# A change to a kernel

A Trainium2 kernel in raw Bass. Each change is traced through the code before it is run; then its result is given, and at the end why.

## The inputs

The reference program's inputs, by name, type and shape:

~~~text
x: float32 [32, 128, 128]
ctx_1024: float32 [32, 128, 128]
g_xattn: float32 [1]
g_ffn: float32 [1]
L0_xattn_W_q: float32 [16, 128, 8]
L0_xattn_W_k: float32 [16, 128, 8]
L0_xattn_W_v: float32 [16, 128, 8]
L0_xattn_W_o: float32 [128, 128]
L0_xattn_b_o: float32 [128]
L0_ffn_W1: float32 [512, 128]
L0_ffn_b1: float32 [512]
L0_ffn_W2: float32 [128, 512]
L0_ffn_b2: float32 [128]
~~~

## The kernel

This version passes the check below.

~~~python
from contextlib import ExitStack
import concourse.bass as bass
from concourse import mybir
P = 128
D = 128
B = 32
H = 16
DK = D // H
FF = 4 * D
FC = FF // P
NPART = 3
PROD = NPART * NPART * DK
MROW = 96
QUAD = 4
UNITS = H // QUAD
PAIRS = H // 2
VW = 2 * DK + 1
VLAG = 2
BODY = 6
LEAD, LAG = 7, 4
RING = 6
FIRST = LAG + 1
LOOPS = (B - LEAD - 1 - FIRST) // BODY
LAST = FIRST + LOOPS * BODY
GROUP = 4
GROUPS = B // GROUP
CTX = 3
XFIRST, XNEXT = 2, 8
LN_EPS = 1e-5
TWO_ONES = 1 + 0x3F80 / 2 ** 23
ALU = mybir.AluOpType
ACT = mybir.ActivationFunctionType
AX = mybir.AxisListType
F32 = mybir.dt.float32
BF16 = mybir.dt.bfloat16
assert BODY % RING == 0 and BODY % (2 * CTX) == 0 and B % CTX == CTX - 1
def entry(T, m):
    return m if isinstance(T, int) else T * BODY + m
def live(T, m):
    return not isinstance(T, int) or 0 <= m < B
def steps(T, m, per=1, part=None):
    part = per if part is None else part
    if isinstance(T, int):
        return 0 if m < 0 else per * m + part if m < B else per * B
    assert per * m + part > 0
    return T * (BODY * per) + (per * m + part)
def after(eng, sem, T, m, per=1, part=None):
    value = steps(T, m, per, part)
    if not isinstance(value, int) or value > 0:
        eng.wait_ge(sem, value)
def transfers(T, m, ring, per=1):
    if isinstance(T, int):
        return 0 if m < 0 else 16 * per * (m // ring + 1)
    assert m // ring + 1 > 0
    return T * (16 * per * (BODY // ring)) + 16 * per * (m // ring + 1)
def landed(eng, sems, T, m, per=1):
    value = transfers(T, m, len(sems), per)
    if not isinstance(value, int) or value > 0:
        eng.wait_ge(sems[m % len(sems)], value)
def periods(eng, period):
    for n in range(-LEAD - 1, FIRST):
        period(0, n)
    with eng.Fori(0, LOOPS) as T:
        for n in range(FIRST, FIRST + BODY):
            period(T, n)
    for n in range(LAST, B + LAG):
        period(0, n)
def build(nc, x, ctxT, W_attn, W_ffn, gates, biases, out, part_dram):
    with ExitStack() as es:
        def sb(name, shape, dt=F32):
            return es.enter_context(nc.sbuf_tensor(name, shape, dt))
        def ps(name, shape, dt=F32):
            return es.enter_context(nc.psum_tensor(name, shape, dt))
        def sem(name):
            return es.enter_context(nc.semaphore(name))
        xs = sb("xs", [P, B, D])
        ctx_sb = sb("ctx_sb", [D, 2 * CTX, P])
        x2T = sb("x2T", [D, B * P])
        w_attn = sb("w_attn", [D, 4, D])
        wq, wk, wv, wo = (w_attn[:, i] for i in range(4))
        w_ffn = sb("w_ffn", [P, 2 * FF + FC])
        w1, w2, b1_sb = w_ffn[:, 0:FF], w_ffn[:, FF:2 * FF], w_ffn[:, 2 * FF:]
        tern = sb("tern", [P, 2, FF])
        wsum = sb("wsum", [P, 2])
        wscale = sb("wscale", [P, 3, 2])
        gate = sb("gate", [P, 2])
        tgate = sb("tgate", [P, 2])
        brow = sb("brow", [1, 2 * D])
        brest = sb("brest", [1, 2, 2 * D])
        bsplit = sb("bsplit", [1, NPART, 2 * D], BF16)
        bparts = sb("bparts", [NPART, 2 * D], BF16)
        ones3 = sb("ones3", [NPART, P], BF16)
        ones = sb("ones", [P, P])
        ident = sb("ident", [P, P])
        identb = sb("identb", [P, P], BF16)
        mhalf = sb("mhalf", [P, 1])
        st1 = sb("st1", [P, 2, 6])
        mv = sb("mv", [P, 2, 2, 2])
        ve = sb("ve", [P, 2, 2])
        negmean = sb("negmean", [P, 2])
        rs1 = sb("rs1", [P, 2])
        xh = sb("xh", [P, 2, D])
        xhT = sb("xhT", [D, 2, P])
        parts = sb("parts", [P, 2, 2, NPART, P], BF16)
        rest = sb("rest", [P, 2, 2, P])
        qa = sb("qa", [P, RING, H, P], BF16)
        ka = sb("ka", [P, RING, H, P], BF16)
        va = sb("va", [P, RING, PAIRS, VW])
        nmax = sb("nmax", [P, 2, H])
        nrest = sb("nrest", [P, 2, 2, H])
        npart = sb("npart", [P, 2, P // H, H], BF16)
        zeros = sb("zeros", [P, 2 * P])
        nT = sb("nT", [NPART * H, 2, P], BF16)
        probs = sb("probs", [P, 2, UNITS, QUAD * P])
        oT = sb("oT", [P, 2, 4 * P])
        rden = sb("rden", [P, 2, H])
        on = sb("on", [P, 2, D])
        onT = sb("onT", [D, 2, P])
        x2 = sb("x2", [P, 2, D])
        st2 = sb("st2", [P, 2, 6])
        rs2 = sb("rs2", [P, 2])
        xh2 = sb("xh2", [P, 2, D])
        hT = sb("hT", [P, 2, FC, GROUP * P])
        res = sb("res", [P, 2, GROUP, D])
        pS = [ps(f"pS{i}", [P, QUAD * P]) for i in range(2)]
        pT = [ps(f"pT{i}", [P, QUAD * P]) for i in range(2)]
        pO = ps("pO", [P, 4 * P])
        pR = ps("pR", [P, 4 * P])
        pA = ps("pA", [P, 4 * P])
        pB = ps("pB", [P, 4 * P])
        pRb = pR[:, :].bitcast(BF16)
        hbank = [pS[0], pS[1], pT[0], pT[1]]
        ybank = [pO, pR]
        x_in = [sem(f"x_in{i}") for i in range(3)]
        ctx_in = [sem(f"ctx_in{i}") for i in range(2)]
        proj_in, w_in, small_in, bias_in = sem("proj_in"), sem("w_in"), sem("small_in"), sem("bias_in")
        parts_stored = [sem(f"parts_stored{i}") for i in range(RING)]
        aug_loaded = [sem(f"aug_loaded{i}") for i in range(RING)]
        max_loaded = [sem(f"max_loaded{i}") for i in range(2)]
        out_stored = [sem(f"out_stored{i}") for i in range(2)]
        ident_zero, ident_made, identb_made, consts_made = (
            sem("ident_zero"), sem("ident_made"), sem("identb_made"), sem("consts_made"))
        q_pad, k_pad = sem("q_pad"), sem("k_pad")
        va_made, pO_made = sem("va_made"), sem("pO_made")
        gates_made, bias_step, bias_split = sem("gates_made"), sem("bias_step"), sem("bias_split")
        wsum_made, wtotal_made, wstep, w_made = sem("wsum_made"), sem("wtotal_made"), sem("wstep"), sem("w_made")
        scored, keyed, pv_done = sem("scored"), sem("keyed"), sem("pv_done")
        o_turned, on_turned, wo_done = sem("o_turned"), sem("on_turned"), sem("wo_done")
        max_turned, xh_turned, projected, v_projected, xh2_turned = sem("max_turned"), sem("xh_turned"), sem("projected"), sem("v_projected"), sem("xh2_turned")
        reduced, bn1_done, mv1_done = sem("reduced"), sem("bn1_done"), sem("mv1_done")
        xh_made, rest_made, rden_made, on_made = sem("xh_made"), sem("rest_made"), sem("rden_made"), sem("on_made")
        x2_made, bn2_done, mv2_done, stats_made = sem("x2_made"), sem("bn2_done"), sem("mv2_done"), sem("stats_made")
        exped, max_copied, o_copied, on_copied = sem("exped"), sem("max_copied"), sem("o_copied"), sem("on_copied")
        xh_copied, v_copied, first_made, x2_kept, xh2_copied = (
            sem("xh_copied"), sem("v_copied"), sem("first_made"), sem("x2_kept"), sem("xh2_copied"))
        nsplit, max_split, rs1_made, mid_made, parts_made, rs2_made, xh2_made = (
            sem("nsplit"), sem("max_split"), sem("rs1_made"), sem("mid_made"), sem("parts_made"), sem("rs2_made"),
            sem("xh2_made"))
        hidden, gelued, y_done, res_made = sem("hidden"), sem("gelued"), sem("y_done"), sem("res_made")
        x_dram = x.rearrange("b s d -> s b d")
        out_dram = out.rearrange("(g b) s d -> g s b d", b=GROUP)
        block = es.enter_context(nc.Block())
        @block.sync
        def _(sp):
            def load_context(T, m):
                after(sp, v_projected, T, m - CTX - 1)
                first, group = max(m, 0), (m + 1) // CTX
                slot = (first + 1) % (2 * CTX)
                count = m + CTX - first
                sp.dma_start(ctx_sb[:, slot:slot + count], ctxT[:, bass.ds(entry(T, first), count), :]
                             ).then_inc(ctx_in[group % 2], 16)
            edges = [0, XFIRST, XNEXT, B]
            for i in range(3):
                part = slice(edges[i], edges[i + 1])
                sp.dma_start(xs[:, part, :], x_dram[:, part, :]).then_inc(x_in[i], 16)
                if i < 2:
                    load_context(0, i * CTX - 1)
            def period(T, n):
                m = n + 1
                if live(T, m):
                    after(sp, max_copied, T, m)
                    sp.dma_start(qa[MROW:MROW + NPART, m % RING], nT[:, m % 2]).then_inc(max_loaded[m % 2], 16)
                m = n + LEAD - 1
                if live(T, m):
                    after(sp, parts_made, T, m)
                    sp.dma_start(part_dram[m % RING].rearrange("w i r s -> r (w i) s"),
                                 parts[:, m % 2].rearrange("p w i s -> p (w i) s")
                                 ).then_inc(parts_stored[m % RING], 16)
                m = n + LEAD - 2
                if live(T, m):
                    if isinstance(T, int) and m < RING:
                        sp.wait_ge(q_pad, m + 1)
                        sp.wait_ge(k_pad, m + 1)
                    landed(sp, parts_stored, T, m)
                    qsrc = part_dram[m % RING, 0].rearrange("i (k h) s -> (i k) (h s)", k=DK)
                    ksrc = part_dram[m % RING, 1].rearrange("j (k h) s -> k j (h s)", k=DK)
                    sp.dma_start(qa[0:PROD, m % RING], qsrc.unsqueeze(1).to_broadcast([NPART * DK, NPART, H * P])
                                 ).then_inc(aug_loaded[m % RING], 16)
                    for i in range(NPART):
                        rows = slice(i * NPART * DK, (i + 1) * NPART * DK)
                        sp.dma_start(ka[rows, m % RING], ksrc).then_inc(aug_loaded[m % RING], 16)
                if live(T, n + LEAD + CTX - 1) and (n + LEAD) % CTX == 0 and n > -LEAD:
                    load_context(T, n + LEAD + CTX - 1)
                if isinstance(T, int) and n == -3:
                    sp.wait_ge(bias_split, 1)
                    sp.dma_start(bparts[:, :], bsplit[:, :, :]).then_inc(bias_in, 16)
            periods(sp, period)
            def store(T, g):
                group = g if isinstance(T, int) else T * 2 + g
                sp.wait_ge(res_made, group + 1)
                sp.dma_start(out_dram[group], res[:, g % 2]).then_inc(out_stored[g % 2], 16)
            with sp.Fori(0, GROUPS // 2) as T:
                for g in range(2):
                    store(T, g)
            for g in range(2):
                sp.wait_ge(out_stored[g], 16 * (GROUPS // 2))
        @block.gpsimd
        def _(pool):
            pool.memset(ident[:, :], 0.0).then_inc(ident_zero, 1)
            pool.wait_ge(ident_zero, 1)
            pool.affine_select(out=ident[:, :], in_=ident[:, :], compare_op=ALU.not_equal, fill=1.0, base=0,
                               pattern=[[-1, P]], channel_multiplier=1).then_inc(ident_made, 1)
            pool.memset(zeros[:, :], 0.0).then_inc(consts_made, 1)
            pool.memset(npart[:, :, :, :], 0.0).then_inc(consts_made, 1)
            pool.memset(mhalf[:, :], -0.5).then_inc(consts_made, 1)
            pool.wait_ge(consts_made, 3)
            def period(T, n):
                m = n + LEAD + 1
                if isinstance(T, int) and m < RING:
                    after(pool, parts_made, T, n + LEAD - 2)
                    after(pool, rs1_made, T, n + LEAD - 1)
                    pool.memset(qa[64:P, m].rearrange("p h s -> p (h s)").bitcast(F32), 0.0).then_inc(q_pad, 1)
                    pool.wait_ge(q_pad, m + 1)
                m, k, before = n + LEAD, n - LAG, (n - 1) % 2
                if live(T, m) or live(T, k):
                    pool.wait_ge(stats_made, T * BODY + (n + LEAD + 1))
                if live(T, m):
                    after(pool, xh_made, T, m - 2)
                    pool.tensor_tensor(rs1[:, m % 2:m % 2 + 1], ve[:, before, 1:2], mhalf[:, :], ALU.pow
                                       ).then_inc(rs1_made, 1)
                if live(T, k):
                    pool.tensor_tensor(rs2[:, k % 2:k % 2 + 1], ve[:, before, 0:1], mhalf[:, :], ALU.pow
                                       ).then_inc(rs2_made, 1)
                m = n + 1
                if live(T, m):
                    s = m % 2
                    after(pool, reduced, T, m, UNITS)
                    after(pool, max_turned, T, m - 2)
                    pool.tensor_tensor(npart[:, s, 0], nmax[:, s], zeros[:, 0:H], ALU.add).then_inc(nsplit, 1)
                    after(pool, nsplit, T, m, 4, 1)
                    pool.tensor_tensor(nrest[:, s, 0], nmax[:, s], npart[:, s, 0], ALU.subtract).then_inc(nsplit, 1)
                    after(pool, nsplit, T, m, 4, 2)
                    pool.tensor_tensor(npart[:, s, 1], nrest[:, s, 0], zeros[:, 0:H], ALU.add).then_inc(nsplit, 1)
                    after(pool, nsplit, T, m, 4, 3)
                    pool.tensor_tensor(npart[:, s, 2], nrest[:, s, 0], npart[:, s, 1], ALU.subtract
                                       ).then_inc(nsplit, 1)
                if live(T, k):
                    after(pool, rs2_made, T, k)
                m = n + LEAD - 1
                s = m % 2
                if live(T, m):
                    after(pool, rest_made, T, m)
                    landed(pool, parts_stored, T, m - 2)
                    pool.tensor_tensor(parts[:, s, :, 1], rest[:, s], zeros[:, :].rearrange("p (w s) -> p w s", w=2),
                                       ALU.add).then_inc(mid_made, 1)
                if live(T, k):
                    pool.tensor_scalar(xh2[:, k % 2], x2[:, k % 2], negmean[:, before:before + 1],
                                       rs2[:, k % 2:k % 2 + 1], ALU.add, ALU.mult).then_inc(xh2_made, 1)
                if live(T, m):
                    after(pool, mid_made, T, m)
                    pool.tensor_tensor(parts[:, s, :, 2], rest[:, s], parts[:, s, :, 1], ALU.subtract
                                       ).then_inc(parts_made, 1)
            periods(pool, period)
        @block.scalar
        def _(act):
            act.dma_start(w_attn[:, :, :], W_attn).then_inc(proj_in, 16)
            act.dma_start(gate[:, :], gates.partition_broadcast(P)).then_inc(small_in, 16)
            act.dma_start(brow[:, :], biases).then_inc(small_in, 16)
            act.dma_start(w_ffn[:, :], W_ffn).then_inc(w_in, 16)
            act.wait_ge(small_in, 16 * 2)
            act.activation(tgate[:, :], gate[:, :], ACT.Tanh).then_inc(gates_made, 1)
            act.wait_ge(va_made, 1)
            def exp(T, n, u):
                if not live(T, n):
                    return
                after(act, keyed, T, n, UNITS, u + 1)
                after(act, pv_done, T, n - 2, 2, u // 2 + 1)
                act.activation(probs[:, n % 2, u], pT[u % 2][:, :], ACT.Exp, scale=float(DK) ** -0.5
                               ).then_inc(exped, 1)
            def period(T, n):
                exp(T, n - 1, 2)
                exp(T, n - 1, 3)
                exp(T, n, 0)
                m = n + LEAD
                if live(T, m):
                    after(act, xh_turned, T, m)
                    act.copy(xhT[:, m % 2], pA[:, 0:P]).then_inc(xh_copied, 1)
                m = n - 4
                if live(T, m):
                    after(act, xh2_turned, T, m)
                    e = entry(T, m)
                    act.copy(x2T[:, bass.ds(e * P, P)], pB[:, 0:P]).then_inc(xh2_copied, 1)
                m = n - 3
                if live(T, m):
                    after(act, x2_made, T, m)
                    act.copy(xs[:, entry(T, m), :], x2[:, m % 2]).then_inc(x2_kept, 1)
                exp(T, n, 1)
                m = n - 2
                if live(T, m):
                    after(act, on_turned, T, m)
                    act.copy(onT[:, m % 2], pB[:, 0:P]).then_inc(on_copied, 1)
                m = n + 1
                if live(T, m):
                    s = m % 2
                    after(act, max_turned, T, m)
                    landed(act, max_loaded, T, m - 2)
                    act.copy(nT[:, s], pRb[0:NPART * H, 0:P]).then_inc(max_copied, 1)
                m = n - 1
                if live(T, m):
                    after(act, pv_done, T, m, 2)
                    after(act, o_turned, T, m - 2)
                    act.copy(oT[:, m % 2], pO[:, :]).then_inc(o_copied, 1)
                m = n + LEAD
                if live(T, m - VLAG):
                    after(act, v_projected, T, m - VLAG)
                if live(T, m):
                    if m < VLAG:
                        after(act, projected, T, m)
                    stored_before(act, T, m)
                    act.copy(parts[:, m % 2, :, 0], pA[:, 0:2 * P].rearrange("p (w s) -> p w s", w=2)
                             ).then_inc(first_made, 1)
                m = n + LEAD - VLAG
                if live(T, m):
                    after(act, pv_done, T, m - RING, 2)
                    act.copy(va[:, m % RING, :, 0:2 * DK],
                             pA[:, 2 * P:3 * P].rearrange("p (j w) -> p j w", j=PAIRS)).then_inc(v_copied, 1)
            def stored_before(eng, T, m):
                landed(eng, parts_stored, T, m - 2)
            periods(act, period)
            def gelu(T, g):
                group = g if isinstance(T, int) else T * 2 + g
                for c in range(FC):
                    act.wait_ge(hidden, group * FC + (c + 1))
                    if not isinstance(T, int) or g >= 2:
                        act.wait_ge(y_done, group - 1)
                    act.activation(hT[:, g % 2, c], hbank[c][:, :], ACT.Gelu, bias=b1_sb[:, c:c + 1]
                                   ).then_inc(gelued, 1)
            gelu(0, 0)
            gelu(0, 1)
            with act.Fori(1, GROUPS // 2) as T:
                for g in range(2):
                    gelu(T, g)
        @block.vector
        def _(dve):
            dve.memset(ones3[:, :], 1.0).then_inc(identb_made, 1)
            dve.memset(va[:, :, :, :], 1.0).then_inc(va_made, 1)
            dve.wait_ge(ident_made, 1)
            dve.tensor_copy(identb[:, :], ident[:, :]).then_inc(identb_made, 1)
            def split_biases():
                dve.wait_ge(small_in, 16 * 2)
                dve.tensor_copy(bsplit[:, 0], brow[:, :]).then_inc(bias_step, 1)
                dve.wait_ge(bias_step, 1)
                dve.tensor_tensor(brest[:, 0], brow[:, :], bsplit[:, 0], ALU.subtract).then_inc(bias_step, 1)
                dve.wait_ge(bias_step, 2)
                dve.tensor_copy(bsplit[:, 1], brest[:, 0]).then_inc(bias_step, 1)
                dve.wait_ge(bias_step, 3)
                dve.tensor_tensor(bsplit[:, 2], brest[:, 0], bsplit[:, 1], ALU.subtract).then_inc(bias_split, 1)
            def weight_sums():
                dve.wait_ge(w_in, 16)
                dve.memset(ones[:, :], 1.0)
                dve.memset(pO[:, :], 0.0).then_inc(pO_made, 1)
                for i, w in enumerate((w1, w2)):
                    ins = dve.tensor_reduce(wsum[:, i:i + 1], w[:, :], AX.X, ALU.add, apply_absolute_value=True)
                ins.then_inc(wsum_made, 1)
            def ternary():
                dve.wait_ge(wtotal_made, 1)
                dve.tensor_scalar(wscale[:, 0], pR[:, 0:2], 1.0 / (D * FF), 1e-8, ALU.mult, ALU.max).then_inc(wstep, 1)
                dve.wait_ge(wstep, 1)
                dve.tensor_scalar(wscale[:, 1], wscale[:, 0], 0.5, None, ALU.mult).then_inc(wstep, 1)
                dve.tensor_scalar(wscale[:, 2], wscale[:, 0], -0.5, None, ALU.mult).then_inc(wstep, 1)
                dve.wait_ge(wstep, 3)
                for i, w in enumerate((w1, w2)):
                    step = 3 + 3 * i
                    dve.tensor_scalar(tern[:, 0], w[:, :], wscale[:, 1, i:i + 1], None, ALU.is_gt).then_inc(wstep, 1)
                    dve.wait_ge(wstep, step + 1)
                    dve.scalar_tensor_tensor(out=tern[:, 1], in0=w[:, :], scalar=wscale[:, 2, i:i + 1],
                                             in1=tern[:, 0], op0=ALU.is_lt, op1=ALU.subtract).then_inc(wstep, 1)
                    dve.wait_ge(wstep, step + 2)
                    dve.tensor_tensor(tern[:, 0], w[:, :], tern[:, 1], ALU.add).then_inc(wstep, 1)
                    dve.wait_ge(wstep, step + 3)
                    dve.tensor_tensor(w[:, :], w[:, :], tern[:, 0], ALU.subtract).then_inc(w_made, 1)
                    dve.wait_ge(w_made, i + 1)
            def row_max(T, m, u):
                if not live(T, m):
                    return
                after(dve, scored, T, m, UNITS, u + 1)
                if u == 0:
                    after(dve, nsplit, T, m - 2, 4)
                dve.tensor_reduce(nmax[:, m % 2, u * QUAD:(u + 1) * QUAD],
                                  pS[u % 2][:, :].rearrange("p (h s) -> p h s", h=QUAD), AX.X, ALU.max,
                                  negate=True).then_inc(reduced, 1)
            def statistics(T, n):
                k, m = n - 3, n + LEAD + 1
                which = slice(0 if live(T, k) else 1, 2 if live(T, m) else 1)
                s = n % 2
                if live(T, k):
                    dve.bn_aggr(mv[:, s, 0], st2[:, k % 2]).then_inc(mv2_done, 1)
                if live(T, m):
                    dve.bn_aggr(mv[:, s, 1], st1[:, m % 2]).then_inc(mv1_done, 1)
                if live(T, k):
                    after(dve, mv2_done, T, k)
                    dve.tensor_scalar(negmean[:, s:s + 1], mv[:, s, 0, 0:1], -1.0, None, ALU.mult)
                if live(T, m):
                    after(dve, mv1_done, T, m)
                if live(T, k) or live(T, m):
                    dve.tensor_scalar(ve[:, s, which], mv[:, s, which, 1], LN_EPS, None, ALU.add).then_inc(stats_made, 1)
            def period(T, n):
                m = n + LEAD + 1
                if isinstance(T, int) and m < RING:
                    dve.memset(ka[64:P, m].rearrange("p h s -> p (h s)").bitcast(F32), TWO_ONES).then_inc(k_pad, 1)
                row_max(T, n + 2, 0)
                m = n + LEAD - 1
                if live(T, m):
                    s = m % 2
                    after(dve, first_made, T, m)
                    after(dve, v_copied, T, m - VLAG)
                    after(dve, parts_made, T, m - 2)
                    dve.tensor_tensor(rest[:, s], pA[:, 0:2 * P].rearrange("p (w s) -> p w s", w=2),
                                      parts[:, s, :, 0], ALU.subtract).then_inc(rest_made, 1)
                row_max(T, n + 2, 1)
                m = n + LEAD
                if live(T, m):
                    after(dve, rs1_made, T, m)
                    after(dve, xh_turned, T, m - 2)
                    dve.tensor_scalar(xh[:, m % 2], xs[:, entry(T, m), :], mv[:, (n - 1) % 2, 1, 0:1],
                                      rs1[:, m % 2:m % 2 + 1], ALU.subtract, ALU.mult).then_inc(xh_made, 1)
                k = n - 3
                if live(T, k):
                    if isinstance(T, int) and k == 0:
                        dve.wait_ge(gates_made, 1)
                    after(dve, wo_done, T, k)
                    after(dve, xh2_made, T, k - 2)
                    after(dve, x2_kept, T, k - 2)
                    dve.scalar_tensor_tensor(out=x2[:, k % 2], in0=pB[:, 0:P], scalar=tgate[:, 0:1],
                                             in1=xs[:, entry(T, k), :], op0=ALU.mult, op1=ALU.add).then_inc(x2_made, 1)
                m = n + LEAD + 1
                if live(T, m):
                    if isinstance(T, int) and m in (0, XFIRST, XNEXT):
                        dve.wait_ge(x_in[(0, XFIRST, XNEXT).index(m)], 16)
                    dve.bn_stats(st1[:, m % 2], xs[:, entry(T, m), :]).then_inc(bn1_done, 1)
                row_max(T, n + 2, 2)
                m = n - 2
                if live(T, m):
                    after(dve, o_turned, T, m)
                    den = pR[:, :].rearrange("p (b c) -> p b c", b=2)[:, :, 2 * DK:2 * P]
                    den = den.rearrange("p b (r c) -> p b r c", r=2)[:, :, :, 0:97:32]
                    dve.reciprocal(rden[:, m % 2].rearrange("p (b r j) -> p b r j", b=2, r=2), den
                                   ).then_inc(rden_made, 1)
                if live(T, k):
                    after(dve, x2_made, T, k)
                    dve.bn_stats(st2[:, k % 2], x2[:, k % 2]).then_inc(bn2_done, 1)
                if live(T, m):
                    after(dve, rden_made, T, m)
                    dve.tensor_tensor(on[:, m % 2].rearrange("p (h k) -> p h k", h=H),
                                      pR[:, :].rearrange("p (h c) -> p h c", h=H)[:, :, 0:DK],
                                      rden[:, m % 2].unsqueeze(2).to_broadcast([P, H, DK]), ALU.mult
                                      ).then_inc(on_made, 1)
                if live(T, k):
                    after(dve, bn2_done, T, k)
                if live(T, n + LEAD + 1):
                    after(dve, bn1_done, T, n + LEAD + 1)
                row_max(T, n + 2, 3)
                statistics(T, n)
                if isinstance(T, int) and n == -4:
                    split_biases()
                    weight_sums()
                if isinstance(T, int) and n == -3:
                    ternary()
            periods(dve, period)
            def residual(T, g):
                group = g if isinstance(T, int) else T * 2 + g
                dve.wait_ge(y_done, group + 1)
                if not isinstance(T, int):
                    dve.wait_ge(out_stored[g], T * 16)
                dve.scalar_tensor_tensor(out=res[:, g], in0=ybank[g][:, :].rearrange("p (b d) -> p b d", b=GROUP),
                                         scalar=tgate[:, 1:2], in1=xs[:, bass.ds(group * GROUP, GROUP), :],
                                         op0=ALU.mult, op1=ALU.add).then_inc(res_made, 1)
            dve.wait_ge(x2_kept, B)
            residual(0, 0)
            residual(0, 1)
            with dve.Fori(1, GROUPS // 2) as T:
                for g in range(2):
                    residual(T, g)
        @block.tensor
        def _(pe):
            pe.wait_ge(ident_made, 1)
            pe.wait_ge(identb_made, 2)
            pe.wait_ge(proj_in, 16)
            def scores(T, n, u):
                if not live(T, n):
                    return
                if u == 0:
                    landed(pe, aug_loaded, T, n, 1 + NPART)
                after(pe, reduced, T, n if u >= 2 else n - 1, UNITS, (u - 2) % UNITS + 1)
                for j in range(QUAD):
                    h = u * QUAD + j
                    mm = pe.matmul(pS[u % 2][:, j * P:(j + 1) * P], qa[0:MROW, n % RING, h], ka[0:MROW, n % RING, h],
                                   start=True, stop=True)
                mm.then_inc(scored, 1)
            def keyed_scores(T, n, u):
                if not live(T, n):
                    return
                if u == 0:
                    landed(pe, max_loaded, T, n)
                after(pe, exped, T, n if u >= 2 else n - 1, UNITS, (u - 2) % UNITS + 1)
                for j in range(QUAD):
                    h = u * QUAD + j
                    mm = pe.matmul(pT[u % 2][:, j * P:(j + 1) * P], ka[:, n % RING, h], qa[:, n % RING, h],
                                   start=True, stop=True)
                mm.then_inc(keyed, 1)
            def probs_v(T, n, b):
                if not live(T, n):
                    return
                after(pe, exped, T, n, UNITS, 2 * b + 2)
                if b == 0:
                    if isinstance(T, int) and n == 0:
                        pe.wait_ge(pO_made, 1)
                    after(pe, v_copied, T, n)
                    after(pe, o_copied, T, n - 1)
                for j in range(4):
                    pr = probs[:, n % 2, 2 * b:2 * b + 2, j * P:(j + 1) * P]
                    mm = pe.matmul(pO[32 * j:32 * j + VW, b * 2 * P:(b + 1) * 2 * P].rearrange("p (r s) -> p r s", r=2),
                                   va[:, n % RING, 4 * b + j], pr, start=True, stop=True)
                mm.then_inc(pv_done, 1)
            def turn_o(T, n):
                if not live(T, n):
                    return
                after(pe, o_copied, T, n)
                after(pe, on_made, T, n - 1)
                after(pe, max_copied, T, n + 2)
                for b in range(2):
                    for r in range(2):
                        at = b * 2 * P + r * (P - DK)
                        mm = pe.transpose(pR[:, at:at + P], oT[:, n % 2, (2 * b + r) * P:(2 * b + r + 1) * P], ident[:, :])
                mm.then_inc(o_turned, 1)
            def turn_on(T, n):
                if not live(T, n):
                    return
                after(pe, on_made, T, n)
                after(pe, xh2_copied, T, n - 2)
                pe.transpose(pB[:, 0:P], on[:, n % 2], ident[:, :]).then_inc(on_turned, 1)
            def project_out(T, n):
                if not live(T, n):
                    return
                after(pe, on_copied, T, n)
                if isinstance(T, int) and n == 0:
                    pe.wait_ge(bias_in, 16)
                pe.matmul(pB[:, 0:P], onT[:, n % 2], wo[:, :], start=True, stop=False)
                pe.matmul(pB[:, 0:P], ones3[:, :], bparts[:, 0:D], start=False, stop=True).then_inc(wo_done, 1)
            def turn_xh2(T, n):
                if not live(T, n):
                    return
                after(pe, xh2_made, T, n)
                after(pe, x2_made, T, n + 1)
                after(pe, xh2_copied, T, n - 1)
                pe.transpose(pB[:, 0:P], xh2[:, n % 2], ident[:, :]).then_inc(xh2_turned, 1)
            def turn_max(T, n):
                if not live(T, n):
                    return
                after(pe, nsplit, T, n, 4)
                after(pe, on_made, T, n - 3)
                pe.transpose(pRb[:, 0:P], npart[:, n % 2].rearrange("p i h -> p (i h)"), identb[:, :]
                             ).then_inc(max_turned, 1)
            def turn_xh(T, n):
                if not live(T, n):
                    return
                after(pe, xh_made, T, n)
                after(pe, rest_made, T, n - 1)
                after(pe, v_copied, T, n - 1 - VLAG)
                pe.transpose(pA[:, 0:P], xh[:, n % 2], ident[:, :]).then_inc(xh_turned, 1)
            def project(T, n):
                if live(T, n):
                    after(pe, xh_copied, T, n)
                    if n == 0 or n % CTX == CTX - 1:
                        group = (n + 1) // CTX
                        pe.wait_ge(ctx_in[group % 2], T * 16 * (BODY // (2 * CTX)) + 16 * (group // 2 + 1))
                    pe.matmul(pA[:, 0:P], wq[:, :], xhT[:, n % 2], start=True, stop=True)
                    pe.matmul(pA[:, P:2 * P], wk[:, :], ctx_sb[:, (n + 1) % (2 * CTX)], start=True, stop=True
                              ).then_inc(projected, 1)
                v = n - VLAG
                if live(T, v):
                    if not live(T, n):
                        pe.wait_ge(rest_made, B)
                        after(pe, v_copied, T, v - 1)
                    pe.matmul(pA[:, 2 * P:3 * P], ctx_sb[:, (v + 1) % (2 * CTX)], wv[:, :], start=True, stop=True
                              ).then_inc(v_projected, 1)
            def period(T, n):
                scores(T, n + 2, 0)
                keyed_scores(T, n - 1, 2)
                project_out(T, n - 3)
                scores(T, n + 2, 1)
                keyed_scores(T, n - 1, 3)
                probs_v(T, n - 1, 0)
                turn_o(T, n - 2)
                scores(T, n + 2, 2)
                keyed_scores(T, n, 0)
                turn_xh(T, n + LEAD)
                turn_xh2(T, n - 4)
                scores(T, n + 2, 3)
                keyed_scores(T, n, 1)
                project(T, n + LEAD)
                turn_on(T, n - 2)
                turn_max(T, n + 1)
                probs_v(T, n - 1, 1)
                if isinstance(T, int) and n == -4:
                    pe.wait_ge(wsum_made, 1)
                    pe.matmul(pR[:, 0:2], ones[:, :], wsum[:, :], start=True, stop=True).then_inc(wtotal_made, 1)
            periods(pe, period)
            def up(T, g):
                group = g if isinstance(T, int) else T * 2 + g
                if isinstance(T, int) and g == 0:
                    pe.wait_ge(w_made, 2)
                    pe.wait_ge(reduced, B * UNITS)
                    pe.wait_ge(exped, B * UNITS)
                    pe.wait_ge(xh2_copied, B)
                    pe.wait_ge(on_made, B)
                for c in range(FC):
                    if not isinstance(T, int) or g >= 1:
                        pe.wait_ge(gelued, (group - 1) * FC + (c + 1))
                    pe.matmul(hbank[c][:, :], w1[:, c * P:(c + 1) * P], x2T[:, bass.ds(group * GROUP * P, GROUP * P)],
                              start=True, stop=True).then_inc(hidden, 1)
            def down(T, g):
                group = g if isinstance(T, int) else T * 2 + g
                pe.wait_ge(gelued, (group + 1) * FC)
                if not isinstance(T, int) or g >= 2:
                    pe.wait_ge(res_made, group - 1)
                for b in range(GROUP):
                    to = ybank[g % 2][:, b * D:(b + 1) * D]
                    for c in range(FC):
                        pe.matmul(to, hT[:, g % 2, c, b * P:(b + 1) * P], w2[:, c * D:(c + 1) * D],
                                  start=(c == 0), stop=False)
                    mm = pe.matmul(to, ones3[:, :], bparts[:, D:2 * D], start=False, stop=True)
                mm.then_inc(y_done, 1)
            up(0, 0)
            up(0, 1)
            down(0, 0)
            up(0, 2)
            down(0, 1)
            with pe.Fori(1, GROUPS // 2 - 1) as T:
                up(T, 1)
                down(T, 0)
                up(T, 2)
                down(T, 1)
            up(0, GROUPS - 1)
            down(0, GROUPS - 2)
            down(0, GROUPS - 1)
def kernel(**inputs):
    import numpy as np
    import concourse.bacc as bacc
    from concourse.bass_utils import run_bass_kernel_spmd
    a = {k: np.asarray(v) for k, v in inputs.items()}
    W_attn = [a["L0_xattn_W_" + w].transpose(1, 2, 0).reshape(D, D) for w in "qk"]
    W_attn.append(a["L0_xattn_W_v"].reshape(2, 2, 4, D, DK).transpose(3, 0, 2, 1, 4).reshape(D, D))
    W_attn.append(a["L0_xattn_W_o"].T)
    laid = {
        "x": a["x"],
        "ctxT": a["ctx_1024"].transpose(2, 0, 1),
        "W_attn": np.stack(W_attn, 1),
        "W_ffn": np.concatenate([
            a["L0_ffn_W1"].T,
            a["L0_ffn_W2"].T.reshape(FC, P, D).transpose(1, 0, 2).reshape(P, FF),
            a["L0_ffn_b1"].reshape(FC, P).T], 1),
        "gates": np.concatenate([a["g_xattn"], a["g_ffn"]]),
        "biases": np.concatenate([a["L0_xattn_b_o"], a["L0_ffn_b2"]]).reshape(1, 2 * D),
    }
    nc = bacc.Bacc("TRN2", target_bir_lowering=False, num_devices=1)
    arrays, aps = {}, []
    for name, v in laid.items():
        arrays[name] = np.ascontiguousarray(v)
        aps.append(nc.dram_tensor(name, arrays[name].shape, F32, kind="ExternalInput").ap())
    out = nc.dram_tensor("out", (B, P, D), F32, kind="ExternalOutput").ap()
    part_dram = nc.dram_tensor("part_dram", (RING, 2, NPART, P, P), BF16, kind="Internal").ap()
    build(nc, *aps, out, part_dram)
    r = run_bass_kernel_spmd(nc, [arrays], core_ids=[0])
    return r.results[0]["out"]
~~~

## The check

Each version is built for the chip and then run in the instruction-level simulator with its race detector on. The run must end, and the outputs must be finite and agree with the reference within bounds. A version can fail by a data race, a semaphore race, a deadlock, NaN or inf, wrong values, a read of memory that it has not written, or a refusal by the build. The simulator fills memory that was never written with NaN and refuses most reads of bytes that still belong to an earlier tile. The race detector takes semaphore waits and drains, with what follows from them, as order. Queue order serves between TensorE's matmuls and transposes, except in the row-tile case below; on another engine it does not order a compute instruction's write after an earlier compute instruction's read, whatever the distance. It also counts as data races, when nothing orders them, two engines on one PSUM bank and 32-partition quadrant, reads included; two matmuls from different row tiles of one tiling mode into one bank and quadrant; and two Pool instructions in which different Q7 cores both read or both write the same 16 partitions, the cores being counted from each operand's start partition. A wait on an engine's compute instruction covers its earlier compute instructions. Most reads of SBUF or PSUM bytes last written under another tensor's name are refused, padding included.

## Change 1, to the kernel above

~~~diff
--- before.py
+++ after.py
@@ -17,9 +17,9 @@
 VW = 2 * DK + 1
 VLAG = 2
 BODY = 6
-LEAD, LAG = 7, 4
+LEAD, LAG = 7, 5
 RING = 6
-FIRST = LAG + 1
+FIRST = LAG
 LOOPS = (B - LEAD - 1 - FIRST) // BODY
 LAST = FIRST + LOOPS * BODY
 GROUP = 4
@@ -93,12 +93,12 @@
         ones = sb("ones", [P, P])
         ident = sb("ident", [P, P])
         identb = sb("identb", [P, P], BF16)
-        mhalf = sb("mhalf", [P, 1])
+        mhalf = sb("mhalf", [P, 2])
         st1 = sb("st1", [P, 2, 6])
         mv = sb("mv", [P, 2, 2, 2])
         ve = sb("ve", [P, 2, 2])
         negmean = sb("negmean", [P, 2])
-        rs1 = sb("rs1", [P, 2])
+        rstd = sb("rstd", [P, 2, 2])
         xh = sb("xh", [P, 2, D])
         xhT = sb("xhT", [D, 2, P])
         parts = sb("parts", [P, 2, 2, NPART, P], BF16)
@@ -118,7 +118,6 @@
         onT = sb("onT", [D, 2, P])
         x2 = sb("x2", [P, 2, D])
         st2 = sb("st2", [P, 2, 6])
-        rs2 = sb("rs2", [P, 2])
         xh2 = sb("xh2", [P, 2, D])
         hT = sb("hT", [P, 2, FC, GROUP * P])
         res = sb("res", [P, 2, GROUP, D])
@@ -153,9 +152,8 @@
         exped, max_copied, o_copied, on_copied = sem("exped"), sem("max_copied"), sem("o_copied"), sem("on_copied")
         xh_copied, v_copied, first_made, x2_kept, xh2_copied = (
             sem("xh_copied"), sem("v_copied"), sem("first_made"), sem("x2_kept"), sem("xh2_copied"))
-        nsplit, max_split, rs1_made, mid_made, parts_made, rs2_made, xh2_made = (
-            sem("nsplit"), sem("max_split"), sem("rs1_made"), sem("mid_made"), sem("parts_made"), sem("rs2_made"),
-            sem("xh2_made"))
+        nsplit, rstd_made, mid_made, parts_made, xh2_made = (
+            sem("nsplit"), sem("rstd_made"), sem("mid_made"), sem("parts_made"), sem("xh2_made"))
         hidden, gelued, y_done, res_made = sem("hidden"), sem("gelued"), sem("y_done"), sem("res_made")
         x_dram = x.rearrange("b s d -> s b d")
         out_dram = out.rearrange("(g b) s d -> g s b d", b=GROUP)
@@ -228,19 +226,18 @@
                 m = n + LEAD + 1
                 if isinstance(T, int) and m < RING:
                     after(pool, parts_made, T, n + LEAD - 2)
-                    after(pool, rs1_made, T, n + LEAD - 1)
+                    if n > -LEAD:
+                        pool.wait_ge(rstd_made, n + LEAD)
                     pool.memset(qa[64:P, m].rearrange("p h s -> p (h s)").bitcast(F32), 0.0).then_inc(q_pad, 1)
                     pool.wait_ge(q_pad, m + 1)
-                m, k, before = n + LEAD, n - LAG, (n - 1) % 2
+                m, k, s = n + LEAD, n - 4, n % 2
+                which = slice(0 if live(T, k) else 1, 2 if live(T, m) else 1)
                 if live(T, m) or live(T, k):
                     pool.wait_ge(stats_made, T * BODY + (n + LEAD + 1))
-                if live(T, m):
-                    after(pool, xh_made, T, m - 2)
-                    pool.tensor_tensor(rs1[:, m % 2:m % 2 + 1], ve[:, before, 1:2], mhalf[:, :], ALU.pow
-                                       ).then_inc(rs1_made, 1)
-                if live(T, k):
-                    pool.tensor_tensor(rs2[:, k % 2:k % 2 + 1], ve[:, before, 0:1], mhalf[:, :], ALU.pow
-                                       ).then_inc(rs2_made, 1)
+                    if live(T, m):
+                        after(pool, xh_made, T, m - 2)
+                    pool.tensor_tensor(rstd[:, s, which], ve[:, 1 - s, which], mhalf[:, which], ALU.pow
+                                       ).then_inc(rstd_made, 1)
                 m = n + 1
                 if live(T, m):
                     s = m % 2
@@ -255,7 +252,7 @@
                     pool.tensor_tensor(npart[:, s, 2], nrest[:, s, 0], npart[:, s, 1], ALU.subtract
                                        ).then_inc(nsplit, 1)
                 if live(T, k):
-                    after(pool, rs2_made, T, k)
+                    pool.wait_ge(rstd_made, T * BODY + (n + LEAD + 1))
                 m = n + LEAD - 1
                 s = m % 2
                 if live(T, m):
@@ -264,8 +261,8 @@
                     pool.tensor_tensor(parts[:, s, :, 1], rest[:, s], zeros[:, :].rearrange("p (w s) -> p w s", w=2),
                                        ALU.add).then_inc(mid_made, 1)
                 if live(T, k):
-                    pool.tensor_scalar(xh2[:, k % 2], x2[:, k % 2], negmean[:, before:before + 1],
-                                       rs2[:, k % 2:k % 2 + 1], ALU.add, ALU.mult).then_inc(xh2_made, 1)
+                    pool.tensor_scalar(xh2[:, k % 2], x2[:, k % 2], negmean[:, 1 - n % 2:2 - n % 2],
+                                       rstd[:, n % 2, 0:1], ALU.add, ALU.mult).then_inc(xh2_made, 1)
                 if live(T, m):
                     after(pool, mid_made, T, m)
                     pool.tensor_tensor(parts[:, s, :, 2], rest[:, s], parts[:, s, :, 1], ALU.subtract
@@ -295,7 +292,7 @@
                 if live(T, m):
                     after(act, xh_turned, T, m)
                     act.copy(xhT[:, m % 2], pA[:, 0:P]).then_inc(xh_copied, 1)
-                m = n - 4
+                m = n - 5
                 if live(T, m):
                     after(act, xh2_turned, T, m)
                     e = entry(T, m)
@@ -430,10 +427,10 @@
                 row_max(T, n + 2, 1)
                 m = n + LEAD
                 if live(T, m):
-                    after(dve, rs1_made, T, m)
+                    dve.wait_ge(rstd_made, T * BODY + (n + LEAD + 1))
                     after(dve, xh_turned, T, m - 2)
                     dve.tensor_scalar(xh[:, m % 2], xs[:, entry(T, m), :], mv[:, (n - 1) % 2, 1, 0:1],
-                                      rs1[:, m % 2:m % 2 + 1], ALU.subtract, ALU.mult).then_inc(xh_made, 1)
+                                      rstd[:, n % 2, 1:2], ALU.subtract, ALU.mult).then_inc(xh_made, 1)
                 k = n - 3
                 if live(T, k):
                     if isinstance(T, int) and k == 0:
@@ -547,7 +544,7 @@
                 if not live(T, n):
                     return
                 after(pe, on_made, T, n)
-                after(pe, xh2_copied, T, n - 2)
+                after(pe, xh2_copied, T, n - 3)
                 pe.transpose(pB[:, 0:P], on[:, n % 2], ident[:, :]).then_inc(on_turned, 1)
             def project_out(T, n):
                 if not live(T, n):
@@ -561,8 +558,9 @@
                 if not live(T, n):
                     return
                 after(pe, xh2_made, T, n)
-                after(pe, x2_made, T, n + 1)
-                after(pe, xh2_copied, T, n - 1)
+                after(pe, x2_made, T, n + 2)
+                if isinstance(T, int):
+                    after(pe, xh2_copied, T, n - 1)
                 pe.transpose(pB[:, 0:P], xh2[:, n % 2], ident[:, :]).then_inc(xh2_turned, 1)
             def turn_max(T, n):
                 if not live(T, n):
@@ -605,7 +603,7 @@
                 scores(T, n + 2, 2)
                 keyed_scores(T, n, 0)
                 turn_xh(T, n + LEAD)
-                turn_xh2(T, n - 4)
+                turn_xh2(T, n - 5)
                 scores(T, n + 2, 3)
                 keyed_scores(T, n, 1)
                 project(T, n + LEAD)
~~~

### Trace

1. The hunks in order.
 - LAG 4→5, FIRST = LAG+1 → LAG: the value stays 5. Epilogue `range(LAST, B + LAG)` gains a period.
 - `mhalf` becomes [P,2]. `rs1` [P,2] and `rs2` [P,2] become `rstd` [P,2,2].
 - Semaphores `rs1_made`, `rs2_made`, `max_split` go; `rstd_made` comes.
 - Pool: the q_pad guard, one pow for both halves, the k wait, the xh2 operands.
 - ACT: the x2T copy moves from entry n-4 to n-5.
 - DVE: the xh wait and scalar.
 - PE: `turn_on` waits for xh2_copied of n-3; `turn_xh2` waits for x2_made of n+2, and xh2_copied only in static periods; `turn_xh2` is called with n-5.

2. Loop bounds. FIRST=5, LOOPS=(32-7-1-5)//6=19//6=3, LAST=23. Prologue n=-8..4, loop 5..22, epilogue 23..36. The last x2T entry is 36-5=31, and Pool's last k=31 falls at n=35. Lowest symbolic index: k=n-5=0 at n=5. In symbolic mode `live` returns True, so entry 0 must be first handled at n=5, T=0: n-5=0 is valid. Other symbolic uses have no lower indices.

3. Asserts in `steps` for symbolic T at n=5: m + part must be above 0. For turn_on (entry 3), `after(xh2_copied, T, 0)` gives 1. For turn_xh2(0), x2_made of entry 2 gives 3; xh2_copied of -1 would give per*m+part = 0 and trip the assert, but `if isinstance(T, int)` skips it. For x2 entry k=n-3=2, xh2_made of 0 gives 1. For keyed etc. nothing changed. The ACT copy waits for xh2_turned of 0, giving 1.

4. The rstd_made counts. DVE `statistics(n)` increments stats_made when k=n-3 or m=n+8 is live: n=-8..34, one each, so stats(n) makes n+9. Pool at n is live for m=n+7 (n≥-7) or k=n-4 (≤35): n=-7..35, and stats_made is awaited at n+8, which is stats(n-1). No gap: m is live for n≤24, k for n≥4. Rstd count after period n is n+8 = n+LEAD+1. DVE xh at n waits n+8: equal. Loop: T*6+(n+8), equal.

5. The q_pad guard: m=n+8<6, so n≤-3. `rstd_made ≥ n+LEAD` for n>-7 is the pow of period n-1, count n+7. Matches. At n=-7 nothing precedes it. The old guard had entry n+6, also the n-1 period. This is a Pool wait on itself and is already issued, so it completes. The parts_made wait n+5 is made in period n-1 (m=n+6 there, minus 1: entry n+5), earlier in Pool order.

6. Does the pow operand set fit? `rstd[:, s, which]` is [P,w], `ve[:, 1-s, which]` is [P,w], `mhalf[:, which]` is [P,w]. (n-1)%2 = 1-n%2 = 1-s holds, negative n included. Is ve written for `which`? At Pool n, k=n-4, m=n+7; DVE statistics(n-1) uses k=n-4, m=n+7: the same slice. Where k is dead and m live, slice(1,2); where m is dead, slice(0,1); in the loop, both. Mhalf is memset whole and consts_made is awaited. Both operands are SBUF from partition 0.

7. Variable `s` in Pool: `s = n % 2` is overwritten by `s = m % 2` afterwards, and the xh2 line uses `n % 2` directly. The slot is right. negmean column 1-n%2 to 2-n%2 is a one-wide slice of (n-1)%2. It was written by statistics(n-1) before its `ve` instruction, whose stats_made covers it.

8. WAR on rstd. Pow at n writes slot n%2, whose readers are those of n-2: DVE xh(n-2) (entry n+5) and Pool xh2(n-2). The pow waits xh_made of m-2 = n+5 when m is live. That closes the DVE reader. When m is dead (n≥25), only column 0 is written, so column 1 is untouched. For column 0, the reader Pool xh2 at n-2 (entry n-6) needs a completion order before pow n on Pool. The old code's `rs2` slot had the same reader: entry k-2's xh2. What gives the order? Pool waits between: `stats_made ≥ n+8`, i.e. statistics(n-1), which comes after DVE x2 at n-1, entry k'=n-4, which waits xh2_made of n-6. That is exactly the xh2 of period n-2. For stats n-1 with n-4≤31, n≤35: live throughout. Closed. Is Pool's own pow column 1 read by Pool? No.

9. WAR on ve and negmean. statistics(n) on DVE writes ve slot n%2, read by Pool pow at n-1 (slot 1-(n-1)%2 = n%2)? Pow n reads slot (n-1)%2; statistics(n+1) rewrites that slot. DVE at period n+1 precedes it with a wait rstd_made ≥ n+9 for xh while n+8≤31, which is pow n+1, past pow n. In the epilogue, n+1≥25 has no xh. Then statistics(n+1) rewriting ve column 0 needs pow n completed. x2 at n+1 (entry n-2) waits xh2_made of n-4, which is Pool period n, after Pool's `rstd_made ≥ n+8`. So pow n is complete and negmean's reader xh2(n-4) at period n is complete too. Closed for entries to 31.
 For n+1=34 (k=31), xh2_made of 29 is the period-33 one: holds.

10. Is there a cyclic wait? DVE x2 at n+1 waits Pool xh2 of period n, which waits stats(n-1) and rest_made of entry n+6 (DVE period n). It also waits `nsplit` steps needing reduced of entry n+1, whose row_max is in DVE period n-1. No loop. DVE xh at n needs pow n, which needs stats(n-1) and xh_made n+5. Pool before pow n has finished period n-1's queue: parts_made of entry n+5 (rest of DVE n-1). Fine. But pow now precedes turn-related waits identically to before.

11. pB ordering on PE. Order in period n: project_out(n-3), turn_xh2(n-5), turn_on(n-2). Readers: DVE x2(n-3) at n, ACT x2T(n-5), ACT onT(n-2). turn_xh2(n-5) overwrites pB after project_out(n-3): it waits x2_made of n-5+2 = n-3. Right. turn_on(n-2) waits xh2_copied of n-5: right. project_out(n-3) waits on_copied of n-3, the copy of the previous turn_on. Right.
 The dropped wait: turn_xh2(n-5) for xh2_copied of n-6 is implied by turn_on in period n-1, which waited xh2_copied of n-6. In static periods it remains; in the tail, turn_on is dead at n≥34: turn_xh2(29) at 34 waits x2_made 31 and copy 28; 30 and 31 follow copies 29 and 30. Fine. In the early loop at n=5, nothing precedes entry 0.

12. turn_xh2(n-5) reads xh2 slot (n-5)%2. Pool writes that slot again at xh2(n-3), in Pool period n+1. What orders that write after the PE read? Pool at n+1 waits stats_made of n+9, i.e. statistics(n). That follows DVE x2(n-3) at n, which depends on project_out(n-3), which precedes turn_xh2(n-5) in PE order: that path alone is not enough. Other Pool waits at period n+1: rstd_made, nsplit and mid_made, its own; xh_made of entry n+6; `reduced` of entry n+2, all four units; `max_turned` of entry n; `rest_made` of entry n+7; parts_stored.
 - reduced(n+2, u=3) is DVE's row_max in period n, from scores(n+2,3), issued by PE in period n after turn_xh2(n-5). The `scored` increment on that later matmul covers the transpose. This reduced wait comes before xh2 in Pool period n+1. It closes for n+2≤31, n≤29.
 - rest_made(n+7) is live for n≤24 only. For n≥30 the rest must be found. Pool period n+1 in 31..35 has m=n+2 dead, and `after(reduced)` is absent.
 Take n=30: PE turn_xh2(25) reads slot 1; Pool period 31 writes xh2(27), slot 1. Pool waits stats_made ≥ 39: statistics(30). DVE period 30 runs: row_max(32) dead, x2(27) after project_out(27); then m=n-2=28: `o_turned` 28, rden, on(28), awaited before statistics. turn_o(28) in PE period 30 is issued before turn_xh2(25). So neither follows turn_xh2(25).

13. Is there another chain at n=30? x2(27) is written after `x2_kept` of 25 and wo_done 27. project_out(27) precedes turn_xh2(25) in period 30. Statistics(30) includes nothing after it. So does Pool xh2(27) wait for turn_xh2(25)? In the old version, turn_xh2(n-4)=26 at period 30 and Pool rewrites slot 26%2 at xh2(28), period 32; the old chain passed through project_out(28) in PE period 31, after turn_xh2(26). The extra lag drops one period of that margin. Here the previous order stops at project_out(27), before turn_xh2(25).14. Search for any missed wait in Pool period 31. `live(T, m)` is false for n+7, n+1 and n+6, so xh_made, reduced, max_turned, rest_made, parts_stored and mid_made waits all vanish. What remains is `stats_made ≥ 39` and `rstd_made ≥ 39`. PE's turn_xh2(25) itself waits x2_made of 27, the same DVE event that statistics(30) follows. The transpose and the Pool write are therefore siblings, each after x2(27), with no edge between them. Same bytes: `xh2[:, 1]`, all 128 partitions, SBUF. Entries 28..31 at Pool 32..35 meet the same gap.

15. Remaining places. project_out's `onT`, `x2_kept` and `xs` rows are unmoved. The x2T copy has distinct columns per entry, and `up` awaits xh2_copied of B. Space growth is a few bytes.

16. Weighing. The rstd merge closes by its counts, and the pB chain closes by turn_on's wait for n-3. The fault is the xh2 slot reuse: the steady state rests on `reduced`, which ends at Pool period 30; from period 31 Pool's write of xh2(27) is unordered against PE's transpose of xh2(25). The missing edge does not depend on timing, so the race detector is expected to report it, with no earlier failure found.

Verdict before the run: it fails with a data race (chance of passing: 7 in 100).

### Result

The version failed with a data race.

~~~text
RaceCondition: Single-core race (core 0)
WRITE(xh2) without proper synchronization with prior op READ(xh2) which is PE instruction #1618, but this WRITE is only synchronized with PE instructions through #1613.
Prior Instruction I-4339 :  PE Matmult wait:S[xh2_copied]>=25 out=[dt.float32@pB_set:[[512, 128], [1, 128]]] in=[dt.float32@ident_set:[[128, 128], [1, 128]], dt.float32@xh2_set+128:[[256, 128], [1, 128]]] start_tensor_calc=True stop_tensor_calc=True is_transpose=True tile_size=(128, 128) tile_position=(0, 0)  update:S[xh2_turned]++1
Current Instruction I-835 :  PL TensorScalarPtr wait:S[rstd_made]>=39 out=[dt.float32@xh2_set+128:[[256, 128], [1, 128]]] in=[dt.float32@x2_set+128:[[256, 128], [1, 128]], dt.float32@negmean_set:[[2, 128], [1, 1]], dt.float32@rstd_set+2:[[4, 128], [1, 1]]] op0=AluOpType.add reverse0=False op1=AluOpType.mult reverse1=False apply_transpose=False is_tensor_scalar_addr=False is_scalar_tensor_tensor=False is_tensor_tensor_scan=False negate_second_output=False  update:S[xh2_made]++1
~~~

## Trying a fix

Steps 12 to 14 found this fault: PE instruction #1618, waiting for xh2_copied>=25, is the transpose of xh2(25), and the Pool write waiting for rstd_made>=39 is xh2(27) in period 31. The repair must make Pool wait on xh2_turned for entry k-2 once `reduced` is gone.

~~~diff
--- before.py
+++ after.py
@@ -262,4 +262,6 @@
                                        ALU.add).then_inc(mid_made, 1)
                 if live(T, k):
+                    if isinstance(T, int):
+                        after(pool, xh2_turned, T, k - 2)
                     pool.tensor_scalar(xh2[:, k % 2], x2[:, k % 2], negmean[:, 1 - n % 2:2 - n % 2],
                                        rstd[:, n % 2, 0:1], ALU.add, ALU.mult).then_inc(xh2_made, 1)
~~~

Pool at n now awaits the transpose of k-2 = n-6, issued in PE period n-1; for xh2(27) that is xh2_turned>=26. The transpose needs x2(27), which needs only xh2_made through 25, so no cycle forms. Loop periods keep the `reduced` chain, and the static guard avoids the assertion at k=1. The remaining risk is a later race on pB or rstd in the tail; their recounted chains close. Chance of passing: 92 in 100.

The patched version passed the check.

The run confirms that the patched version passes the check; it was not run on a chip. The patch cures the fault with the missing edge. In periods 23 to 30 `reduced` already gives that order, so there it adds nothing; no part of the change is lost. The cause's "must" is too strong: DVE could wait before `statistics`. "needs only xh2_made through 25" is false: `x2` of 27 also waits on `wo_done` and `x2_kept`, though neither depends on Pool's write of `xh2` for 27, so there is still no cycle.

## Why change 1 failed

A slot may be rewritten only after its last reader has finished; program order on each engine does not supply that across engines. With `turn_xh2(T, n - 4)`, `project_out` of entry k followed the transpose of entry k-2 on PE, and Pool's write followed it through DVE. With `turn_xh2(T, n - 5)` the transpose is issued after that `project_out`, and from Pool period 31 no `reduced` wait supplies the lost order. The Trainium skill's architecture overview says engines run in parallel and synchronize only through semaphores, so a chip could transpose entry 27's data as entry 25.

The trace in hindsight. The forecast before the run was right, by the real cause. Steps 12 to 14 decided it, and their account of the waits left in Pool period 31 holds. The patched version adds only waits on `xh2_turned` and passes, which bears out the trace's account of `rstd`, `ve`, `negmean` and the `pB` chain for the simulator.

To carry over. When a reader of a two-slot buffer is moved a period later and its writer is not, find the wait that orders the next write after that read, and test it again in the epilogue, where waits guarded by `live` on leading entries disappear.
